# A change to a kernel

A Trainium2 kernel in raw Bass. Each change is traced through the code before it is run; then its result is given, and at the end why.

## The inputs

From the reference program:

~~~python
kernel_name = 'mk_macaron_d2_jaxref_r8_e0b0c8'
~~~

The reference program's inputs, by name, type and shape:

~~~text
L0_attn_x: float32 [4, 512, 128]
L0_attn_wq: float32 [128, 128]
L0_attn_wk: float32 [128, 128]
L0_attn_wv: float32 [128, 128]
L0_attn_out_w: float32 [128, 128]
L0_attn_out_b: float32 [128]
L0_ffn_q_node_w: float32 [15, 128]
L0_ffn_q_node_b: float32 [15]
L0_ffn_q_w1: float32 [16, 128, 64]
L0_ffn_q_b1: float32 [16, 64]
L0_ffn_q_w2: float32 [16, 64, 128]
L0_ffn_q_b2: float32 [16, 128]
L0_ffn_k_node_w: float32 [15, 128]
L0_ffn_k_node_b: float32 [15]
L0_ffn_k_w1: float32 [16, 128, 64]
L0_ffn_k_b1: float32 [16, 64]
L0_ffn_k_w2: float32 [16, 64, 128]
L0_ffn_k_b2: float32 [16, 128]
L0_ffn_v_node_w: float32 [15, 128]
L0_ffn_v_node_b: float32 [15]
L0_ffn_v_w1: float32 [16, 128, 64]
L0_ffn_v_b1: float32 [16, 64]
L0_ffn_v_w2: float32 [16, 64, 128]
L0_ffn_v_b2: float32 [16, 128]
L1_attn_norm_w: float32 [128]
L1_attn_W_in: float32 [128, 512]
L1_attn_conv_w: float32 [256, 4]
L1_attn_conv_b: float32 [256]
L1_attn_W_x: float32 [256, 96]
L1_attn_W_dt: float32 [64, 256]
L1_attn_b_dt: float32 [256]
L1_attn_A_log: float32 [256, 16]
L1_attn_D: float32 [256]
L1_attn_W_out: float32 [256, 128]
L1_ffn_gate_w: float32 [8, 128]
L1_ffn_gate_bias: float32 [8]
L1_ffn_w1: float32 [8, 256, 128]
L1_ffn_w2: float32 [8, 128, 256]
L1_ffn_w3: float32 [8, 256, 128]
L1_ffn_sw1: float32 [256, 128]
L1_ffn_sw2: float32 [128, 256]
L1_ffn_sw3: float32 [256, 128]
~~~

## The kernel

This version passes the check below. Parts that the changes do not touch are left out, as marked.

~~~python
from contextlib import ExitStack
import numpy as np
import concourse.bass as bass
from concourse import mybir
F32 = mybir.dt.float32
F32R = mybir.dt.float32r
BF16 = mybir.dt.bfloat16
ALU = mybir.AluOpType
ACT = mybir.ActivationFunctionType
AX_X = mybir.AxisListType.X
P = 128
T = 512
NT = T // P
BATCHES = 4
PAIRS = BATCHES // 2
LEAVES, LEAF_W, TREES = 16, 64, 3
M1 = LEAVES * LEAF_W // P
STEPS = TREES * M1
EXPERTS, MLPS = 8, 9
MSTEPS = MLPS * 2
HEADS, DH, SLOTS = 16, 8, 6
NSTATE, NHALF = 16, 2
EPS = 1e-5
LEAF_SCALE = float(np.float32(1.0) / np.sqrt(P).astype(np.float32))
HEAD_SCALE = float(1.0 / np.sqrt(np.float32(DH)))
LAYERS = ["ffn", "mha", "ffn", "moe", "mamba", "moe"]
UNITS = [(kind, batch) for kind in LAYERS for batch in range(2)]
COUNT = {kind: sum(1 for u in UNITS if u[0] == kind) for kind in LAYERS}
COUNT["unit"], COUNT["pair"] = len(UNITS), 1
PART_RUNS = [(0, 3, 0), (3, 2, 1), (5, 1, 2)]
QUADS = HEADS // 4
# ... lines 32 to 35 left out
def heads_plan():
# ... lines 37 to 41 left out
    for step in range(NS2):
        at = [int(early + rate * (step + n)) for n in range(2)]
        plan[step] = jobs[at[0]:at[1]]
        if step % STEPS_4 == 5 and step > STEPS_4:
            plan[step].append(("rows", step // STEPS_4 - 1))
    plan[NS2] = [("rows", QUADS - 1)]
    return plan
HEADS_PLAN = heads_plan()
RING_OF_4 = len(HEADS_PLAN[-1]) - 8
HEADS_JOBS = [job for step in sorted(HEADS_PLAN) for job in HEADS_PLAN[step]]
DVE_STAGES = {0: "stats", 2: "rows", 4: "rms", 6: "low", 8: "first", 10: "second", 12: "third",
              14: "fourth", 15: "ranks", 16: "combine", 17: "row"}
POOL_STAGES = {0: "guess", 3: "rms", 8: "exp 0", 9: "exp 1", 10: "exp 2", 11: "exp 3"}
ACT_STAGES = {5: "high", 8: "exp 0"}
PE_STAGES = {4: "turn", 7: "first", 9: "second", 11: "third", 13: "fourth", 18: "weights"}
HEAD_DVE_STAGES = {0: "stats", 2: "rows", 6: "low", 7: "first", 9: "second", 10: "third", 11: "fourth", 12: "k first",
                   14: "k second", 15: "k rest", 16: "k last"}
HEAD_ACT_STAGES = {5: "high", 10: "q 0", 11: "q 1", 12: "q 2", 15: "k 0", 16: "k 1", 17: "k 2"}
HEAD_PE_STAGES = {4: "turn", 7: "first", 9: "second", 12: "k first", 14: "k second"}
FFN_LAG = 7
MOE_LAG = 2
ATTEND_AT = {0: [("values", 0)], 1: [("score", 2), ("turn", 1)], 3: [("turn", 2), ("score", 3)],
             5: [("weigh", 0), ("weigh", 1), ("weigh", 2), ("turn", 3)], 7: [("weigh", 3)]}
EXPS = [f"exp {t}" for t in range(NT)]
HEAD_PARTS = [f"{side} {c}" for side in "qk" for c in range(3)]
HEAD_ROTATIONS = ["first", "second", "k first", "k second"]
HEAD_RESIDUALS = ["third", "fourth", "k rest", "k last"]
HEAD_LAG = 11
def stage_at(table, i, kind):
    late = ("turn", "high", "low")
    if kind == "mha" and table is not POOL_STAGES:
        for own, ahead in ((DVE_STAGES, HEAD_DVE_STAGES), (ACT_STAGES, HEAD_ACT_STAGES), (PE_STAGES, HEAD_PE_STAGES)):
            if table is own:
                return ahead.get(i)
    if kind == "mamba":
        kept = late + ("stats", "rows", "rms", "guess")
        table = {n + 2 * (name in late): name for n, name in table.items() if name in kept}
    return table.get(i)
MAX_ROW = SLOTS * DH
class Signal:
    def __init__(self, sem, kind, per, step=1):
        self.sem, self.kind, self.per, self.step = sem, kind, per, step
        self.made = 0
    def by(self, instruction):
        self.made += 1
        instruction.then_inc(self.sem, self.step)
    def at(self, k, i):
        assert 0 <= k * self.per + i and i < self.per and k < COUNT[self.kind]
        return (k * self.per + i + 1) * self.step
    def whole(self):
        assert self.made == self.per * COUNT[self.kind], (self.made, self.per, self.kind)
def program(nc, A, out):
    with ExitStack() as ctx:
        def sb(name, shape, dt=F32, stack=ctx):
            return stack.enter_context(nc.sbuf_tensor(name, shape, dt))
        def sem(name):
            return ctx.enter_context(nc.semaphore(name))
        bank = ctx.enter_context(nc.psum_tensor("bank", [P, 8, T], F32))
        fw1 = [sb(f"fw1_{s}", [P, TREES, M1 * P], F32R) for s in "hl"]
        fw2 = [sb(f"fw2_{s}", [P, TREES, M1, P], F32R) for s in "hl"]
        mw = [sb(f"mw_{s}", [P, MLPS, 6, P], F32R) for s in "hl"]
        aw = [sb(f"aw_{s}", [P, 5, P], F32R) for s in "hl"]
        win = [sb(f"win_{s}", [P, 4, P], F32R) for s in "hl"]
        rw = [sb(f"rw_{s}", [P, 96 + EXPERTS], F32R) for s in "hl"]
        biasw = sb("biasw", [P, TREES * (M1 * P + P)], BF16)
        b1w = biasw[:, 0:TREES * M1 * P].rearrange("p (t n) -> p t n", t=TREES)
        b2w = biasw[:, TREES * M1 * P:].rearrange("p (t n) -> p t n", t=TREES)
        owT = sb("owT", [P, P])
        out_b = sb("out_b", [P, P])
        half = sb("half", [P, NT, EXPERTS])
        euler = sb("euler", [P, NT, EXPERTS])
        wx = sb("wx", [P, NHALF, 96])
        wdt = sb("wdt", [64, NHALF, P])
# ... lines 115 to 120 left out
        amat = sb("amat", [P, NHALF, NSTATE])
        gate_b = sb("gate_b", [P, EXPERTS])
        tri = sb("tri", [P, EXPERTS, EXPERTS])
        ident = sb("ident", [P, P])
        cbf = sb("cbf", [P, 3, P], BF16)
# ... lines 126 to 128 left out
        X = sb("X", [P, 2, NT, P])
        xn = sb("xn", [P, 2, NT, P])
        xT = [sb(f"xT_{s}", [P, 2, T], F32R) for s in "hl"]
        R = sb("R", [P, 2, TREES, T], BF16)
        xm = [R[:, p, 0:2, :].rearrange("p a t -> p (a t)").bitcast(F32).rearrange("p (t d) -> p t d", t=NT)
              for p in range(2)]
        cmp = [R[:, p, 1:3, :].rearrange("p a t -> p (a t)").bitcast(F32)
               .rearrange("p (c t a b) -> p c t a b", c=2, t=NT, a=EXPERTS) for p in range(2)]
        dbit = sb("dbit", [96, T], BF16)
        st = sb("st", [P, NT, 6])
        mv = sb("mv", [P, NT, 2])
        small = sb("small", [P, 8, NT])
        preload, y0, ve, y2, rstd, gmax, gsum, grec = (small[:, i, :] for i in range(8))
        gbuf = sb("gbuf", [P, 8, NT, EXPERTS])
        glog, gexp, gsc, gbi, grank, gcmb, gr1, gr2 = (gbuf[:, i] for i in range(8))
        cparts = sb("cparts", [P, NT, 96], BF16)
        s = ExitStack()
        stage_fw1 = sb("stage_fw1", [P, TREES, M1 * P], F32, s)
        stage_fw2 = sb("stage_fw2", [P, TREES, M1, P], F32, s)
        stage_b = sb("stage_b", [P, TREES * (M1 * P + P)], F32, s)
        rest_b = sb("rest_b", [P, TREES * (M1 * P + P)], F32, s)
        stage_m8 = sb("stage_m8", [P, 6 * P], F32, s)
        s.close()
        stage_ma, stage_mb = stage_fw1[:].rearrange("p t n -> p (t n)"), stage_fw2[:].rearrange("p t m d -> p (t m d)")
        spare = R[:].rearrange("p a b t -> p (a b t)").bitcast(F32)
        stage_aw, stage_win, stage_rw = spare[:, 0:640], spare[:, 640:1152], spare[:, 1152:1152 + 96 + EXPERTS]
        mwf = [mw[c][:].rearrange("p e n d -> p (e n d)") for c in range(2)]
        HALF_MW = EXPERTS * 3 * P
        splits = [("fw1_in", [fw1[c][:].rearrange("p t n -> p (t n)") for c in range(2)],
                   stage_fw1[:].rearrange("p t n -> p (t n)")),
                  ("fw2_in", [fw2[c][:].rearrange("p t m d -> p (t m d)") for c in range(2)],
                   stage_fw2[:].rearrange("p t m d -> p (t m d)")),
                  ("small_in", [aw[c][:].rearrange("p n d -> p (n d)") for c in range(2)], stage_aw),
                  ("small_in", [win[c][:].rearrange("p n d -> p (n d)") for c in range(2)], stage_win),
                  ("small_in", [rw[c][:] for c in range(2)], stage_rw),
                  ("small_in", [mwf[c][:, 2 * HALF_MW:] for c in range(2)], stage_m8[:]),
                  ("mwa_in", [mwf[c][:, 0:HALF_MW] for c in range(2)], stage_ma),
                  ("mwb_in", [mwf[c][:, HALF_MW:2 * HALF_MW] for c in range(2)], stage_mb)]
        s = ExitStack()
        f_h = [sb(f"f_h{c}", [P, 4, T], F32R, s) for c in "hl"]
        f_q = [sb(f"f_q{c}", [P, T], F32R, s) for c in "hl"]
        f_k = [sb(f"f_k{c}", [P, T], F32R, s) for c in "hl"]
        f_vT = sb("f_vT", [P, T], F32, s)
        f_v = sb("f_v", [P, NT, P], F32, s)
        f_p = sb("f_p", [P, 2, T], F32, s)
        f_pT = sb("f_pT", [P, NT, T], F32, s)
        f_s = sb("f_s", [P, 5, NT], F32, s)
        s.close()
        s = ExitStack()
        m_sl = sb("m_sl", [P, 2, T], F32, s)
        m_t = sb("m_t", [P, 2, T], F32, s)
        m_h = sb("m_h", [P, 3, T], F32, s)
        m_hh = [sb(f"m_hh{c}", [P, 3, T], F32R, s) for c in "hl"]
        m_yT = sb("m_yT", [P, T], F32, s)
        s.close()
        s = ExitStack()
        a_q = sb("a_q", [P, HEADS // 2, T], BF16, s)
        a_k = sb("a_k", [P, HEADS, T], BF16, s)
        a_v = sb("a_v", [P, NT, HEADS, 32], F32, s)
        a_p = sb("a_p", [P, 4, 2, T], F32, s)
# ... lines 189 to 198 left out
        def a_rot(p):
            return [xn[:, b].rearrange("p t d -> p (t d)") for b in (p, 1 - p)]
# ... lines 201 to 212 left out
        n_bc = sb("n_bc", [96, T], BF16, s)
        n_r = sb("n_r", [96, T], F32, s)
        n_mid = sb("n_mid", [96, T], BF16, s)
        s.close()
        n_cv = n_cor = n_hc
        n_abs, n_u, n_ln, n_low, n_pos = n_db, n_h, n_da, n_cs, n_dtx
        stack_dram = nc.dram_tensor("stack_dram", [2, 2, P // 2, HEADS // 2, T], BF16, kind="Internal").ap()
        max_dram = nc.dram_tensor("max_dram", [QUADS, 12, T], BF16, kind="Internal").ap()
        signals = []
        def sig(name, kind, per, step=1):
            signals.append(Signal(sem(name), kind, per, step))
            return signals[-1]
        arrived = {name: sem(name) for name in ("fw1_in", "bias_in", "fw2_in", "small_in", "mwa_in", "mwb_in")}
        taps_done = sem("taps_done")
        rows_in = sem("rows_in")
        split_done = sem("split_done")
        setup_done = sem("setup_done")
        x_first = sem("x_first")
        x_last = sem("x_last")
        pair_done = sem("pair_done")
        low_done = sem("low_done")
        bias_act = sem("bias_act")
        bias_dve = sem("bias_dve")
        amat_done = sem("amat_done")
        unit_done = sem("unit_done")
# ... lines 238 to 261 left out
        f_lo = sig("f_lo", "ffn", STEPS)
        f_s2 = sig("f_s2", "ffn", STEPS)
        f_evh = sig("f_evh", "ffn", TREES)
        f_evl = sig("f_evl", "ffn", 2)
        f_vtr = sig("f_vtr", "ffn", 1)
        f_vok = sig("f_vok", "ffn", 1)
        f_sco = sig("f_sco", "ffn", NT)
        f_max = sig("f_max", "ffn", NT)
        f_prob = sig("f_prob", "ffn", NT)
        f_ptr = sig("f_ptr", "ffn", NT)
        f_pok = sig("f_pok", "ffn", NT)
        f_pv = sig("f_pv", "ffn", NT)
        m_a = sig("m_a", "moe", MSTEPS)
        m_b = sig("m_b", "moe", MSTEPS)
        m_cr = sig("m_cr", "moe", EXPERTS)
        m_silu = sig("m_silu", "moe", MSTEPS)
        m_ts = sig("m_ts", "moe", 2 * EXPERTS)
        m_hs = sig("m_hs", "moe", MSTEPS)
        m_hi = sig("m_hi", "moe", MSTEPS)
        m_lo = sig("m_lo", "moe", MSTEPS)
        m_s2 = sig("m_s2", "moe", MSTEPS)
        m_y = sig("m_y", "moe", 1)
        m_ytr = sig("m_ytr", "moe", 1)
        m_res = sig("m_res", "moe", 1)
        a_proj = sig("a_proj", "mha", 4)
# ... lines 287 to 290 left out
        a_res = sig("a_res", "mha", 4)
        a_fill = sig("a_fill", "pair", 3)
        a_vok = sig("a_vok", "mha", 1)
        a_wr = sig("a_wr", "mha", 12, 16)
        a_ldq = [sig(f"a_ldq_{n}", "mha", 1, 16) for n in range(2)]
        a_ldk = [sig(f"a_ldk_{n}", "mha", 2, 16) for n in range(2)]
        a_rld = sig("a_rld", "pair", 1, 16)
        a_s1 = sig("a_s1", "mha", QUADS * NS1)
        a_m1 = sig("a_m1", "mha", QUADS * NS1)
# ... lines 300 to 345 left out
        NU = len(UNITS)
        def runs_on(u):
            return UNITS[u] in (("ffn", 0), ("moe", 0))
        def done_before(u):
            return 4 * sum(not runs_on(v) for v in range(u))
        def unit_end(eng, j, u):
            if runs_on(u):
                return
            eng.drain().then_inc(unit_done, 1)
            if u < NU - 1:
                eng.wait_ge(unit_done, done_before(u + 1))
            else:
                eng.wait_ge(pair_done, j + 1)
        def job_bank(i):
            return (4, 5, 2, 3)[i % 4] if i < RING_OF_4 else 4 + i % 2
        def flat(ap):
            return ap.rearrange("p a b -> p (a b)")
# ... lines 363 to 365 left out
        NSMALL = 17
        @block.sync
        def _(sp):
            def load(dst, name, signal, part=slice(None)):
                sp.dma_start(dst, A[name][:, part] if name == "mw" else A[name]).then_inc(arrived[signal], 16)
            load(splits[0][2], "fw1", "fw1_in")
            load(stage_b[:], "bias", "bias_in")
            load(splits[1][2], "fw2", "fw2_in")
            small = [(stage_aw, "aw"), (stage_win, "win"), (stage_rw, "rw")] + \
                    [(t[:], name) for t, name in ((owT, "owT"), (wx, "wx"), (wdt, "wdt"), (wout, "wout"), (col, "col"),
                                                  (amat, "a_log"), (gate_b, "gate_b"), (tri, "tri"), (ident, "ident"),
                                                  (out_b, "out_b"), (cbf, "cbf"), (tree, "tree"), (pick, "pick"))]
            assert len(small) + 1 == NSMALL
            for dst, name in small:
                load(dst, name, "small_in")
            load(stage_m8[:], "mw", "small_in", slice(2 * HALF_MW, None))
            sp.dma_start(X[:, 0], A["x"][0].rearrange("t p d -> p t d")).then_inc(x_first, 16)
            sp.wait_ge(low_done, 1)
            load(stage_ma, "mw", "mwa_in", slice(0, HALF_MW))
            sp.wait_ge(low_done, 2)
            load(stage_mb, "mw", "mwb_in", slice(HALF_MW, 2 * HALF_MW))
            for side, name in enumerate(("q_rows", "k_rows")):
                for odd in range(2):
                    sp.dma_start(stack_dram[side, odd, MAX_ROW:], A[name][:, odd]).then_inc(rows_in, 16)
            sp.wait_ge(rows_in, 64)
            with sp.Fori(0, PAIRS) as j:
                sp.dma_start(X[:, 1], A["x"][bass.ds(j * 2 + 1, 1)].rearrange("o t p d -> p (o t) d")).then_inc(x_in, 16)
                for u, (kind, p) in enumerate(UNITS):
                    k = kth[u]
                    if kind == "mha":
                        if k % 2 == 0:
                            sp.wait_ge(unit_done, done_before(u))
                        else:
                            sp.wait_ge(a_s2.sem, a_s2.at(k - 1, NS2 - 1))
                        sp.wait_ge(a_wr.sem, a_wr.at(k, 11))
                        for n in range(2):
                            pairs = slice(4 * n, 4 * n + 4)
                            a_ldq[n].by(sp.dma_start(a_q[:, pairs], stack_dram[0].rearrange("o r h t -> (o r) h t")[:, pairs]))
                            for odd in range(2):
                                a_ldk[n].by(sp.dma_start(a_k[64 * odd:64 * odd + 64, 8 * n + odd:8 * n + 8:2],
                                                         stack_dram[1, odd][:, pairs]))
                        for quad in range(QUADS):
# ... lines 408 to 410 left out
                            for odd in range(2):
                                r = 64 * odd + MAX_ROW
                                a_mld[quad].by(sp.dma_start(a_q[r:r + 3, 2 * quad:2 * quad + 2],
                                                      max_dram[quad].rearrange("(c h o) t -> o c h t", c=3, o=2)[odd]))
                    if u + 1 < NU and UNITS[u + 1][0] == "mha":
                        k = kth[u + 1]
                        if k == 0:
                            sp.wait_ge(setup_done, 3)
                            a_rld.by(sp.dma_start(rope[:], A["rope"]))
                        for side in range(2):
# ... lines 421 to 441 left out
        def _(pool):
            pool.memset(half[:], -0.5)
            pool.memset(euler[:], float(np.exp(np.float32(1.0))))
            pool.memset(cparts[:], 0.0)
            pool.wait_ge(arrived["small_in"], 16 * NSMALL)
            for c in range(4):
                nc.gpsimd.tensor_scalar(taps[:, c, :], ident[:], conv_w[:, 1, c:c + 1], None, ALU.mult) \
                    .then_inc(taps_done, 1)
                pool.wait_ge(taps_done, c + 1)
            pool.drain().then_inc(setup_done, 1)
            pool.wait_ge(setup_done, 3)
            def prologue(u, stage):
                if u == NU:
# ... lines 455 to 467 left out
            def hand_over(u, i):
                if u + 1 < NU:
                    prologue(u + 1, stage_at(POOL_STAGES, i, UNITS[u + 1][0]))
# ... lines 471 to 512 left out
        def _(act):
            def arrival(signal):
                act.wait_ge(arrived[signal], 16 * (NSMALL if signal == "small_in" else 1))
            def bias_part(first, src):
                bias_rows = biasw[first:P]
                nc.scalar.activation(bias_rows, src[first:P], ACT.Copy).then_inc(bias_act, 1)
            for n, (signal, dst, src) in enumerate(splits):
                arrival(signal)
                nc.scalar.activation(dst[0], src, ACT.Copy).then_inc(split_done, 1)
                if n == 0:
                    arrival("bias_in")
                    bias_part(0, stage_b)
                if n == 1:
# ... lines 526 to 535 left out
            act.wait_ge(bias_act, 3)
            act.drain().then_inc(setup_done, 1)
            act.wait_ge(setup_done, 3)
            def prologue(j, u, stage):
                if u == NU:
# ... lines 541 to 543 left out
                if stage == "high":
                    act.wait_ge(g_tr.sem, g_tr.at(u, 0))
                    g_xh.by(act.activation(xT[0][:, p, :], bank[:, 7, :], ACT.Copy,
                                           scale=norm_w if kind == "mamba" else 1.0))
                if stage == "exp 0" and kind == "moe" and UNITS[u - 1][0] != "moe":
                    act.wait_ge(e_sub.sem, e_sub.at(k, 0))
                    for t in range(NT):
                        e_exp.by(act.activation(gexp[:, t], glog[:, t], ACT.Exp))
                if stage in HEAD_PARTS and kind == "mha":
                    side, c = divmod(HEAD_PARTS.index(stage), 3)
                    if c == 0:
                        act.wait_ge(a_rotd.sem, a_rotd.at(k, side))
                    else:
                        act.wait_ge(a_res.sem, a_res.at(k, 2 * side + c - 1))
                    if side == 1 and c == 0:
                        act.wait_ge(a_wr.sem, a_wr.at(k, 5))
                    a_prt.by(act.activation(a_parts[:, c, :], a_rot(p)[0], ACT.Copy))
            def ffn(j, u, k):
                p = UNITS[u][1]
                for i in range(STEPS + 1):
                    if i < STEPS:
                        act.wait_ge(f_s1.sem, f_s1.at(k, i))
                        if i >= 4 or p == 1:
                            act.wait_ge(f_s2.sem, f_s2.at(k, i - 4))
                        f_hi.by(act.activation(f_h[0][:, i % 4, :], bank[:, i % 3, :], ACT.Relu))
                    hand_over(j, u, i - FFN_LAG * p)
                    if p == 1:
                        if i in (2, 4):
                            copy_pT(j, k - 1, i // 2)
                            probs(j, k - 1, i // 2 + 1)
                        if i == 6:
                            copy_pT(j, k - 1, 3)
                    if i in (11, 19):
                        t = (11, 19).index(i)
                        act.wait_ge(f_s2.sem, f_s2.at(k, M1 * t + M1 - 1))
                        f_evh.by(act.activation((f_q, f_k)[t][0][:], bank[:, 3 + t, :], ACT.Copy))
                    if i in (21, 23):
                        probs(j, k, (i - 21) // 2)
                    if i == 23:
                        copy_pT(j, k, 0)
                act.wait_ge(f_s2.sem, f_s2.at(k, STEPS - 1))
                f_evh.by(act.activation(f_vT[:], bank[:, 3, :], ACT.Copy))
                if p == 0:
                    return
# ... lines 588 to 592 left out
            def probs(j, k, qt):
                act.wait_ge(f_max.sem, f_max.at(k, qt))
                if qt >= 2:
                    act.wait_ge(f_ptr.sem, f_ptr.at(k, qt - 2))
                f_prob.by(act.activation(f_p[:, qt % 2, :], bank[:, 5, :], ACT.Exp, bias=f_s[:, 1, qt:qt + 1],
                                         scale=LEAF_SCALE, accum_out=f_s[:, 2, qt:qt + 1]))
            def copy_pT(j, k, qt):
                act.wait_ge(f_ptr.sem, f_ptr.at(k, qt))
                f_pok.by(act.activation(f_pT[:, :, qt * P:(qt + 1) * P],
                                        bank[:, 6, :].rearrange("p (t q) -> p t q", t=NT), ACT.Copy))
            def moe(j, u, k):
                p = UNITS[u][1]
                for i in range(MSTEPS + 1):
                    if i < MSTEPS:
                        act.wait_ge(m_a.sem, m_a.at(k, i))
                        if i >= 2:
                            act.wait_ge(m_ts.sem, m_ts.at(k, i - 2))
                        elif p == 1:
                            act.wait_ge(m_hs.sem, m_hs.at(k, i - 2))
                        m_silu.by(act.activation(m_sl[:, i % 2, :], bank[:, i % 2, :], ACT.Silu))
                    if i >= 1:
                        act.wait_ge(m_hs.sem, m_hs.at(k, i - 1))
                        if i - 1 >= 3 or p == 1:
                            act.wait_ge(m_s2.sem, m_s2.at(k, i - 4))
                        m_hi.by(act.activation(m_hh[0][:, (i - 1) % 3, :], m_h[:, (i - 1) % 3, :], ACT.Copy))
                    hand_over(j, u, i - MOE_LAG * p)
                act.wait_ge(m_s2.sem, m_s2.at(k, MSTEPS - 1))
                m_y.by(act.activation(m_yT[:], bank[:, 6, :], ACT.Copy))
# ... lines 621 to 641 left out
            def max_rows(k, quad):
                act.wait_ge(a_mtr.sem, a_mtr.at(k, quad))
                if quad >= 1:
                    act.wait_ge(a_mwr.sem, a_mwr.at(k, quad - 1))
                b = job_bank(HEADS_JOBS.index(("turn", quad)))
                a_mok.by(act.activation(a_mT, bank[0:12, b, 0:T // 2].bitcast(BF16), ACT.Copy))
            def heads_out(k, g):
                act.wait_ge(a_pv.sem, a_pv.at(k, NT * g + NT - 1))
                if g >= 1:
                    act.wait_ge(a_otr.sem, a_otr.at(k, g - 1))
                a_osb.by(act.activation(a_o[:], bank[:, 6, :], ACT.Copy))
# ... lines 653 to 690 left out
            def hand_over(j, u, i):
                if u + 1 < NU:
                    prologue(j, u + 1, stage_at(ACT_STAGES, i, UNITS[u + 1][0]))
# ... lines 694 to 700 left out
        def _(dve):
            V = nc.vector
            for n, (_, dst, src) in enumerate(splits):
                dve.wait_ge(split_done, n + 1)
                V.tensor_tensor(dst[1], src, dst[0].bitcast(F32), ALU.subtract).then_inc(low_done, 1)
                if n == 0:
                    dve.wait_ge(bias_act, 1)
                    V.tensor_tensor(rest_b[64:128, :], stage_b[64:128, :], biasw[64:128, :], ALU.subtract) \
                        .then_inc(bias_dve, 1)
                if n == 1:
                    dve.wait_ge(bias_act, 2)
                    V.tensor_tensor(rest_b[96:128, :], rest_b[96:128, :], biasw[96:128, :], ALU.subtract) \
                        .then_inc(bias_dve, 1)
            dve.wait_ge(low_done, len(splits))
            dve.wait_ge(bias_dve, 2)
            V.memset(ve, 1.0).then_inc(setup_done, 1)
            dve.wait_ge(setup_done, 3)
            steps = [0]
            def step(j, ins):
                steps[0] += 1
                ins.then_inc(dve_step, 1)
                dve.wait_ge(dve_step, steps[0])
            def newton(j):
                step(j, V.tensor_tensor(y2, y0, y0, ALU.mult))
                step(j, V.tensor_tensor(y2, y2, ve, ALU.mult))
                step(j, V.tensor_scalar(y2, y2, -0.5, 1.5, ALU.mult, ALU.add))
                step(j, V.tensor_tensor(rstd, y2, y0, ALU.mult))
            def stats(j, src):
                for t in range(NT):
                    ins = V.bn_stats(st[:, t, :], src[:, t, :])
                step(j, ins)
                for t in range(NT):
                    ins = V.bn_aggr(mv[:, t, :], st[:, t, :])
                step(j, ins)
            def prologue(j, u, stage):
# ... lines 736 to 778 left out
                if kind == "mha":
                    if stage in HEAD_ROTATIONS:
                        rotate(j, k, p, *divmod(HEAD_ROTATIONS.index(stage), 2))
                    if stage in HEAD_RESIDUALS:
                        residual(k, p, *divmod(HEAD_RESIDUALS.index(stage), 2))
                if kind == "moe":
                    if stage == "first":
                        dve.wait_ge(e_log.sem, e_log.at(k, 0))
                        raw = bank[:, 7, 0:NT * EXPERTS].rearrange("p (t e) -> p t e", t=NT)
                        step(j, V.tensor_reduce(gmax, raw, AX_X, ALU.max))
                        e_sub.by(V.tensor_tensor(glog, raw, per_token(gmax), ALU.subtract))
                    if stage == "fourth":
                        dve.wait_ge(e_exp.sem, e_exp.at(k, NT - 1))
# ... lines 792 to 799 left out
            def per_token(v):
                return v.unsqueeze(2).to_broadcast([P, NT, EXPERTS])
            def scores(j):
                step(j, V.tensor_reduce(gsum, gexp, AX_X, ALU.add))
                step(j, V.reciprocal(grec, gsum))
                step(j, V.tensor_tensor(gsc, gexp, per_token(grec), ALU.mult))
                step(j, V.tensor_tensor(gbi, gsc, gate_b[:].unsqueeze(1).to_broadcast([P, NT, EXPERTS]), ALU.add))
            def ranks(j, cmp):
                full = [P, NT, EXPERTS, EXPERTS]
                other = gbi.unsqueeze(2).to_broadcast(full)
                own = gbi.unsqueeze(3).to_broadcast(full)
                V.tensor_tensor(cmp[:, 0], other, own, ALU.is_gt)
                step(j, V.tensor_tensor(cmp[:, 1], other, own, ALU.is_equal))
                step(j, V.tensor_tensor(cmp[:, 1], cmp[:, 1], tri[:].unsqueeze(1).to_broadcast(full), ALU.mult))
                step(j, V.tensor_tensor(cmp[:, 0], cmp[:, 0], cmp[:, 1], ALU.add))
                step(j, V.tensor_reduce(grank, cmp[:, 0], AX_X, ALU.add))
            def combine(j):
                step(j, V.scalar_tensor_tensor(gcmb, grank, 1.5, gsc, ALU.is_lt, ALU.mult))
                step(j, V.tensor_copy(cparts[:, :, 0:8], gcmb))
                step(j, V.tensor_tensor(gr1, gcmb, cparts[:, :, 0:8], ALU.subtract))
                step(j, V.tensor_copy(cparts[:, :, 32:40], gr1))
                step(j, V.tensor_tensor(gr2, gr1, cparts[:, :, 32:40], ALU.subtract))
                e_prt.by(V.tensor_copy(cparts[:, :, 64:72], gr2))
            def add_rows(j, p, src, scale=1.0):
                return V.scalar_tensor_tensor(flat(X[:, p]), src, scale, flat(X[:, p]), ALU.mult, ALU.add)
            def ffn(j, u, k, p):
                for i in range(STEPS):
                    dve.wait_ge(f_hi.sem, f_hi.at(k, i))
                    f_lo.by(V.scalar_tensor_tensor(f_h[1][:, i % 4, :], bank[:, i % 3, :], 0.0,
                                                   f_h[0][:, i % 4, :].bitcast(F32), ALU.max, ALU.subtract))
                    if p == 1:
                        if i == 0:
                            rows_of_v(k - 1)
                        if i in (1, 3):
                            score_max(j, k - 1, 2 + i // 2)
                        if i == 7:
                            weighted(j, k - 1, 0)
                    hand_over(j, u, i - FFN_LAG * p)
                    if i in (11, 19):
                        t = (11, 19).index(i)
                        dve.wait_ge(f_evh.sem, f_evh.at(k, t))
                        f_evl.by(V.tensor_tensor((f_q, f_k)[t][1][:], bank[:, 3 + t, :], (f_q, f_k)[t][0][:].bitcast(F32),
                                                 ALU.subtract))
                    if i in (20, 22):
                        score_max(j, k, (i - 20) // 2)
# ... lines 845 to 851 left out
            def rows_of_v(k):
                dve.wait_ge(f_vtr.sem, f_vtr.at(k, 0))
                f_vok.by(V.tensor_copy(f_v[:], bank[:, 3, :].rearrange("p (t d) -> p t d", t=NT)))
            def weighted(j, k, p):
                dve.wait_ge(f_prob.sem, f_prob.at(k, 3))
                step(j, V.reciprocal(f_s[:, 3, :], f_s[:, 2, :]))
                step(j, V.tensor_scalar(f_s[:, 4, :], f_s[:, 3, :], 0.5, None, ALU.mult))
                dve.wait_ge(f_pv.sem, f_pv.at(k, NT - 1))
                for qt in range(NT):
                    ins = V.scalar_tensor_tensor(X[:, p, qt, :], bank[:, 4, qt * P:(qt + 1) * P], f_s[:, 4, qt:qt + 1],
                                                 X[:, p, qt, :], ALU.mult, ALU.add)
                step(j, ins)
            def score_max(j, k, qt):
                dve.wait_ge(f_sco.sem, f_sco.at(k, qt))
                step(j, V.tensor_reduce(f_s[:, 0, qt:qt + 1], bank[:, 5, :], AX_X, ALU.max))
                f_max.by(V.tensor_scalar(f_s[:, 1, qt:qt + 1], f_s[:, 0, qt:qt + 1], -LEAF_SCALE, None, ALU.mult))
            def moe(j, u, k, p):
                for i in range(MSTEPS):
                    e = i // 2
                    dve.wait_ge(m_b.sem, m_b.at(k, i))
                    dve.wait_ge(m_silu.sem, m_silu.at(k, i))
                    if i >= 3 or p == 1:
                        dve.wait_ge(m_lo.sem, m_lo.at(k, i - 3))
                    if e < EXPERTS:
                        m_ts.by(V.tensor_tensor(m_t[:, i % 2, :], m_sl[:, i % 2, :], bank[:, 2 + i % 2, :], ALU.mult))
                        dve.wait_ge(m_ts.sem, m_ts.at(k, i))
                        dve.wait_ge(m_cr.sem, m_cr.at(k, e))
                        m_hs.by(V.tensor_tensor(m_h[:, i % 3, :], m_t[:, i % 2, :], bank[:, 4 + e % 2, :], ALU.mult))
                    else:
                        m_hs.by(V.tensor_tensor(m_h[:, i % 3, :], m_sl[:, i % 2, :], bank[:, 2 + i % 2, :], ALU.mult))
                    if i == 1 and p == 1:
                        mixed(j, k - 1, 0)
                    hand_over(j, u, i - MOE_LAG * p)
                if p == 1:
                    mixed(j, k, p)
            def mixed(j, k, p):
                dve.wait_ge(m_ytr.sem, m_ytr.at(k, 0))
                m_res.by(add_rows(j, p, bank[:, 7, :], 0.5))
                dve.wait_ge(m_res.sem, m_res.at(k, 0))
# ... lines 891 to 908 left out
            def normalise(j, k, g):
                dve.wait_ge(a_otr.sem, a_otr.at(k, g))
                if g >= 1:
                    dve.wait_ge(a_norm.sem, a_norm.at(k, g - 1))
                src = bank[:, job_bank(HEADS_JOBS.index(("rows", g))), :].rearrange("p (t c w) -> p t c w", t=NT, c=4)
                step(j, V.reciprocal(a_rec[:], src[:, :, :, DH]))
                a_norm.by(V.tensor_tensor(a_rows[:, :, 32 * g:32 * g + 32].rearrange("p t (c d) -> p t c d", d=DH),
                                          src[:, :, :, 0:DH], a_rec[:].unsqueeze(3).to_broadcast([P, NT, 4, DH]),
                                          ALU.mult))
            def rotate(j, k, p, side, c):
                dve.wait_ge(a_rld.sem, a_rld.at(0, 0))
                dve.wait_ge(a_proj.sem, a_proj.at(k, 2 * side + c))
                if side == 1:
                    dve.wait_ge(a_prt.sem, a_prt.at(k, 2))
                full, other = a_rot(p)
                a_took.by(V.scalar_tensor_tensor((full, other)[c], bank[:, 7, :], HEAD_SCALE if side == 0 else 1.0,
                                                 rope[:, c, :], ALU.mult, ALU.mult))
                if c == 1:
                    dve.wait_ge(a_took.sem, a_took.at(k, 2 * side + 1))
                    a_rotd.by(V.tensor_tensor(full, full, other, ALU.add))
            def residual(k, p, side, c):
                dve.wait_ge(a_prt.sem, a_prt.at(k, 3 * side + c))
                a_res.by(V.tensor_tensor(a_rot(p)[0], a_rot(p)[0], a_parts[:, c, :], ALU.subtract))
            def head_job(j, k, job, n):
                if job == "rows":
                    normalise(j, k, n)
                if job == "slot":
                    quad, (qt, h0, nh) = n // NS1, SLOTS_4[n % NS1]
                    w = (qt + 1) * P
                    dve.wait_ge(a_s1.sem, a_s1.at(k, n))
                    src = bank[:, job_bank(HEADS_JOBS.index((job, n))), 0:nh * w].rearrange("p (h w) -> p h w", w=w)
                    a_m1.by(V.tensor_reduce(a_mx[:, quad, qt, h0:h0 + nh], src, AX_X, ALU.max, negate=True))
                    if n % NS1 == NS1 - 1:
                        max_parts(j, k, quad)
            def max_parts(j, k, quad):
                dve.wait_ge(a_m1.sem, a_m1.at(k, quad * NS1 + NS1 - 1))
                step(j, V.tensor_copy(a_mp[:, quad, :, 0, :], a_mx[:, quad]))
                step(j, V.tensor_tensor(a_mr[:], a_mx[:, quad], a_mp[:, quad, :, 0, :], ALU.subtract))
                step(j, V.tensor_copy(a_mp[:, quad, :, 1, :], a_mr[:]))
                step(j, V.tensor_tensor(a_mx[:, quad], a_mr[:], a_mp[:, quad, :, 1, :], ALU.subtract))
                a_mpt.by(V.tensor_copy(a_mp[:, quad, :, 2, :], a_mx[:, quad]))
# ... lines 950 to 1008 left out
            def hand_over(j, u, i):
                if u + 1 < NU:
                    prologue(j, u + 1, stage_at(DVE_STAGES, i, UNITS[u + 1][0]))
# ... lines 1012 to 1019 left out
        def _(pe):
            mm = nc.tensor.matmul
            pe.wait_ge(setup_done, 3)
            def product(dst, w, x, start=True, stop=True):
                mm(dst, w[0], x[0], start=start, stop=False)
                mm(dst, w[0], x[1], start=False, stop=False)
                return mm(dst, w[1], x[0], start=False, stop=stop)
            def xs(p):
                return [xT[0][:, p, :], xT[1][:, p, :]]
            def rows(dst, src, idn):
                for t in range(NT):
                    ins = nc.tensor.transpose(dst(t), src(t), idn)
                return ins
            def back(b, src):
                return rows(lambda t: bank[:, b, t * P:(t + 1) * P], lambda t: src[:, t * P:(t + 1) * P], ident[:])
# ... lines 1035 to 1073 left out
            def ready(j, u):
                kind, p = UNITS[u]
                pe.wait_ge(g_xl.sem, g_xl.at(u, 0))
            def ffn(j, u, k, p):
# ... lines 1078 to 1080 left out
                for i in range(STEPS + 2):
# ... lines 1082 to 1088 left out
                    if i >= 2:
# ... lines 1090 to 1093 left out
                        if i2 == 2 * M1:
                            pe.wait_ge(f_evl.sem, f_evl.at(k, 0))
                        if i2 == 0 and p == 1:
                            pe.wait_ge(f_vok.sem, f_vok.at(k - 1, 0))
                        if m == 0:
                            mm(acc, b2w[:, t, :], R[:, p, t, :], start=True, stop=False)
                        f_s2.by(product(acc, [fw2[c][:, t, m, :] for c in range(2)],
                                        [f_h[c][:, i2 % 4, :] for c in range(2)], start=False, stop=m == M1 - 1))
                    if p == 1 and i < FFN_LAG + 1:
                        attend(j, k - 1, ATTEND_AT.get(i, ()))
                    hand_over(j, u, i - FFN_LAG * p)
# ... lines 1105 to 1110 left out
            def attend(j, k, items):
                for what, qt in items:
                    if what == "values":
                        pe.wait_ge(f_evh.sem, f_evh.at(k, 2))
                        f_vtr.by(back(3, f_vT))
                    else:
                        {"score": score, "turn": turn, "weigh": weigh}[what](j, k, qt)
            def score(j, k, qt):
                if qt == 0:
                    pe.wait_ge(f_evl.sem, f_evl.at(k, 1))
                else:
                    pe.wait_ge(f_prob.sem, f_prob.at(k, qt - 1))
                f_sco.by(product(bank[:, 5, :], [f_q[c][:, qt * P:(qt + 1) * P] for c in range(2)],
                                 [f_k[c][:] for c in range(2)]))
            def turn(j, k, qt):
                pe.wait_ge(f_prob.sem, f_prob.at(k, qt))
                if qt:
                    pe.wait_ge(f_pok.sem, f_pok.at(k, qt - 1))
                f_ptr.by(rows(lambda t: bank[:, 6, t * P:(t + 1) * P],
                              lambda t: f_p[:, qt % 2, t * P:(t + 1) * P], ident[:]))
            def weigh(j, k, qt):
                pe.wait_ge(f_pok.sem, f_pok.at(k, qt))
                pe.wait_ge(f_vok.sem, f_vok.at(k, 0))
                for kt in range(NT):
                    ins = mm(bank[:, 4, qt * P:(qt + 1) * P], f_pT[:, kt, qt * P:(qt + 1) * P], f_v[:, kt, :],
                             start=kt == 0, stop=kt == NT - 1)
                f_pv.by(ins)
            def moe(j, u, k, p):
                x = xs(p)
                ready(j, u)
                for i in range(MSTEPS + 3):
                    if i < MSTEPS:
                        e, m = divmod(i, 2)
                        if i >= 2:
                            pe.wait_ge(m_ts.sem, m_ts.at(k, i - 2))
                        elif p == 1:
                            pe.wait_ge(m_hs.sem, m_hs.at(k, i - 2))
                        m_a.by(product(bank[:, i % 2, :], [mw[c][:, e, m, :] for c in range(2)], x))
                        m_b.by(product(bank[:, 2 + i % 2, :], [mw[c][:, e, 2 + m, :] for c in range(2)], x))
                        if m == 0 and e < EXPERTS:
                            if e == 0:
                                pe.wait_ge(e_row.sem, e_row.at(k, 0))
                            if e >= 2:
                                pe.wait_ge(m_hs.sem, m_hs.at(k, i - 3))
                            m_cr.by(mm(bank[:, 4 + e % 2, :], pick[:, e:e + 1].to_broadcast([96, P]), R[0:96, p, 0, :],
                                       start=True, stop=True))
                    if i >= 3:
                        i2 = i - 3
                        e, m = divmod(i2, 2)
                        pe.wait_ge(m_lo.sem, m_lo.at(k, i2))
                        if i2 == 0 and p == 1:
                            pe.wait_ge(m_y.sem, m_y.at(k - 1, 0))
                        m_s2.by(product(bank[:, 6, :], [mw[c][:, e, 4 + m, :] for c in range(2)],
                                        [m_hh[c][:, i2 % 3, :] for c in range(2)], start=i2 == 0, stop=i2 == MSTEPS - 1))
                    hand_over(j, u, i - MOE_LAG * p)
                    if i == 1 and p == 1:
                        rows_of_y(k - 1)
                if p == 1:
                    rows_of_y(k)
            def rows_of_y(k):
                pe.wait_ge(m_y.sem, m_y.at(k, 0))
                m_ytr.by(back(7, m_yT))
# ... lines 1173 to 1225 left out
            def rows_of_half(k, n):
                pe.wait_ge(a_ldq[n].sem, a_ldq[n].at(k, 0))
                pe.wait_ge(a_ldk[n].sem, a_ldk[n].at(k, 1))
            def bank_free(k, i):
                if i < RING_OF_4:
                    i -= 2
                if i >= 2:
                    job, n = HEADS_JOBS[i - 2]
                    signal = {"slot": a_m1, "turn": a_mok, "rows": a_norm}[job]
                    pe.wait_ge(signal.sem, signal.at(k, n))
# ... lines 1236 to 1300 left out
            def hand_over(j, u, i):
                if u + 1 < NU:
                    prologue(j, u + 1, stage_at(PE_STAGES, i, UNITS[u + 1][0]))
# ... lines 1304 to 1348 left out
    def parts(v):
        got = []
        for _ in range(3):
            got.append(v.astype(bf).astype(f))
            v = v - got[-1]
        return got
# ... lines 1355 to 1365 left out
    def by_parity(rows):
        return rows.reshape(16, HEADS // 2, 2, T).transpose(0, 2, 1, 3).astype(bf)
# ... lines 1368 to 1374 left out
    def zeros(*shape):
        return np.zeros(shape, f)
# ... lines 1377 to 1393 left out
    mw = zeros(P, MLPS, 6, P)
# ... lines 1395 to 1411 left out
    for at, name in ((13, "conv_b"), (15, "b_dt"), (17, "D")):
        col[:, at:at + 2] = a[f"L1_attn_{name}"].reshape(NHALF, P).T
    d["gate_b"] = np.broadcast_to(a["L1_ffn_gate_bias"], (P, EXPERTS))
    d.update(fw1=fw1.reshape(P, -1), fw2=fw2.reshape(P, -1), bias=bias, rw=rw, col=col, mw=mw.reshape(P, -1))
    d["aw"], d["win"] = d["aw"].reshape(P, -1), d["win"].reshape(P, -1)
    return d
def kernel(**inputs):
# ... lines 1419 to 1424 left out
    for name, a in layouts({n: _np.asarray(v) for n, v in inputs.items()}).items():
        a = _np.ascontiguousarray(a)
        arrays[f"in_{name}_dram"] = a
        args[name] = nc.dram_tensor(f"in_{name}_dram", a.shape, _mybir.dt.from_np(a.dtype), kind="ExternalInput").ap()
    out = nc.dram_tensor("out_dram", (BATCHES, NT, P, P), F32, kind="ExternalOutput").ap()
# ... lines 1430 to 1433 left out
~~~

## The check

Each version is built for the chip and then run in the instruction-level simulator with its race detector on. The run must end, and the outputs must be finite and agree with the reference within bounds. A version can fail by a data race, a semaphore race, a deadlock, NaN or inf, wrong values, a read of memory that it has not written, or a refusal by the build. The simulator fills memory that was never written with NaN and refuses most reads of bytes that still belong to an earlier tile. The race detector takes semaphore waits and drains, with what follows from them, as order. Queue order serves between TensorE's matmuls and transposes, except in the row-tile case below; on another engine it does not order a compute instruction's write after an earlier compute instruction's read, whatever the distance. It also counts as data races, when nothing orders them, two engines on one PSUM bank and 32-partition quadrant, reads included; two matmuls from different row tiles of one tiling mode into one bank and quadrant; and two Pool instructions in which different Q7 cores both read or both write the same 16 partitions, the cores being counted from each operand's start partition. A wait on an engine's compute instruction covers its earlier compute instructions. Most reads of SBUF or PSUM bytes last written under another tensor's name are refused, padding included.

## Change 1, to the kernel above

~~~diff
--- before.py
+++ after.py
@@ -59,6 +59,7 @@
 HEAD_ACT_STAGES = {5: "high", 10: "q 0", 11: "q 1", 12: "q 2", 15: "k 0", 16: "k 1", 17: "k 2"}
 HEAD_PE_STAGES = {4: "turn", 7: "first", 9: "second", 12: "k first", 14: "k second"}
 FFN_LAG = 7
+SPLIT_AT = (1, list(range(8, 24, 2))[:EXPERTS])
 MOE_LAG = 2
 ATTEND_AT = {0: [("values", 0)], 1: [("score", 2), ("turn", 1)], 3: [("turn", 2), ("score", 3)],
              5: [("weigh", 0), ("weigh", 1), ("weigh", 2), ("turn", 3)], 7: [("weigh", 3)]}
@@ -149,11 +150,10 @@
         rest_b = sb("rest_b", [P, TREES * (M1 * P + P)], F32, s)
         stage_m8 = sb("stage_m8", [P, 6 * P], F32, s)
         s.close()
-        stage_ma, stage_mb = stage_fw1[:].rearrange("p t n -> p (t n)"), stage_fw2[:].rearrange("p t m d -> p (t m d)")
         spare = R[:].rearrange("p a b t -> p (a b t)").bitcast(F32)
         stage_aw, stage_win, stage_rw = spare[:, 0:640], spare[:, 640:1152], spare[:, 1152:1152 + 96 + EXPERTS]
         mwf = [mw[c][:].rearrange("p e n d -> p (e n d)") for c in range(2)]
-        HALF_MW = EXPERTS * 3 * P
+        ROUTED = EXPERTS * 6 * P
         splits = [("fw1_in", [fw1[c][:].rearrange("p t n -> p (t n)") for c in range(2)],
                    stage_fw1[:].rearrange("p t n -> p (t n)")),
                   ("fw2_in", [fw2[c][:].rearrange("p t m d -> p (t m d)") for c in range(2)],
@@ -161,9 +161,7 @@
                   ("small_in", [aw[c][:].rearrange("p n d -> p (n d)") for c in range(2)], stage_aw),
                   ("small_in", [win[c][:].rearrange("p n d -> p (n d)") for c in range(2)], stage_win),
                   ("small_in", [rw[c][:] for c in range(2)], stage_rw),
-                  ("small_in", [mwf[c][:, 2 * HALF_MW:] for c in range(2)], stage_m8[:]),
-                  ("mwa_in", [mwf[c][:, 0:HALF_MW] for c in range(2)], stage_ma),
-                  ("mwb_in", [mwf[c][:, HALF_MW:2 * HALF_MW] for c in range(2)], stage_mb)]
+                  ("small_in", [mwf[c][:, ROUTED:] for c in range(2)], stage_m8[:])]
         s = ExitStack()
         f_h = [sb(f"f_h{c}", [P, 4, T], F32R, s) for c in "hl"]
         f_q = [sb(f"f_q{c}", [P, T], F32R, s) for c in "hl"]
@@ -173,6 +171,7 @@
         f_p = sb("f_p", [P, 2, T], F32, s)
         f_pT = sb("f_pT", [P, NT, T], F32, s)
         f_s = sb("f_s", [P, 5, NT], F32, s)
+        w_stage = sb("w_stage", [P, 2, 6 * P], F32, s)
         s.close()
         s = ExitStack()
         m_sl = sb("m_sl", [P, 2, T], F32, s)
@@ -222,7 +221,7 @@
         def sig(name, kind, per, step=1):
             signals.append(Signal(sem(name), kind, per, step))
             return signals[-1]
-        arrived = {name: sem(name) for name in ("fw1_in", "bias_in", "fw2_in", "small_in", "mwa_in", "mwb_in")}
+        arrived = {name: sem(name) for name in ("fw1_in", "bias_in", "fw2_in", "small_in")}
         taps_done = sem("taps_done")
         rows_in = sem("rows_in")
         split_done = sem("split_done")
@@ -271,6 +270,9 @@
         f_ptr = sig("f_ptr", "ffn", NT)
         f_pok = sig("f_pok", "ffn", NT)
         f_pv = sig("f_pv", "ffn", NT)
+        w_in = [sig(f"w_in_{n}", "pair", EXPERTS // 2, 16) for n in range(2)]
+        w_hi = sig("w_hi", "pair", EXPERTS)
+        w_lo = sig("w_lo", "pair", EXPERTS)
         m_a = sig("m_a", "moe", MSTEPS)
         m_b = sig("m_b", "moe", MSTEPS)
         m_cr = sig("m_cr", "moe", EXPERTS)
@@ -378,18 +380,18 @@
             assert len(small) + 1 == NSMALL
             for dst, name in small:
                 load(dst, name, "small_in")
-            load(stage_m8[:], "mw", "small_in", slice(2 * HALF_MW, None))
+            load(stage_m8[:], "mw", "small_in", slice(ROUTED, None))
             sp.dma_start(X[:, 0], A["x"][0].rearrange("t p d -> p t d")).then_inc(x_first, 16)
-            sp.wait_ge(low_done, 1)
-            load(stage_ma, "mw", "mwa_in", slice(0, HALF_MW))
-            sp.wait_ge(low_done, 2)
-            load(stage_mb, "mw", "mwb_in", slice(HALF_MW, 2 * HALF_MW))
             for side, name in enumerate(("q_rows", "k_rows")):
                 for odd in range(2):
                     sp.dma_start(stack_dram[side, odd, MAX_ROW:], A[name][:, odd]).then_inc(rows_in, 16)
             sp.wait_ge(rows_in, 64)
             with sp.Fori(0, PAIRS) as j:
                 sp.dma_start(X[:, 1], A["x"][bass.ds(j * 2 + 1, 1)].rearrange("o t p d -> p (o t) d")).then_inc(x_in, 16)
+                for e in range(EXPERTS):
+                    if e >= 2:
+                        sp.wait_ge(w_lo.sem, w_lo.at(0, e - 2))
+                    w_in[e % 2].by(sp.dma_start(w_stage[:, e % 2], A["mw"][:, e * 6 * P:(e + 1) * 6 * P]))
                 for u, (kind, p) in enumerate(UNITS):
                     k = kth[u]
                     if kind == "mha":
@@ -566,6 +568,10 @@
                         if i >= 4 or p == 1:
                             act.wait_ge(f_s2.sem, f_s2.at(k, i - 4))
                         f_hi.by(act.activation(f_h[0][:, i % 4, :], bank[:, i % 3, :], ACT.Relu))
+                    if k == SPLIT_AT[0] and i in SPLIT_AT[1]:
+                        e = SPLIT_AT[1].index(i)
+                        act.wait_ge(w_in[e % 2].sem, w_in[e % 2].at(0, e // 2))
+                        w_hi.by(act.activation(mwf[0][:, e * 6 * P:(e + 1) * 6 * P], w_stage[:, e % 2], ACT.Copy))
                     hand_over(j, u, i - FFN_LAG * p)
                     if p == 1:
                         if i in (2, 4):
@@ -827,6 +833,11 @@
                     dve.wait_ge(f_hi.sem, f_hi.at(k, i))
                     f_lo.by(V.scalar_tensor_tensor(f_h[1][:, i % 4, :], bank[:, i % 3, :], 0.0,
                                                    f_h[0][:, i % 4, :].bitcast(F32), ALU.max, ALU.subtract))
+                    if k == SPLIT_AT[0] and i - 1 in SPLIT_AT[1]:
+                        e = SPLIT_AT[1].index(i - 1)
+                        dve.wait_ge(w_hi.sem, w_hi.at(0, e))
+                        w_lo.by(V.tensor_tensor(mwf[1][:, e * 6 * P:(e + 1) * 6 * P], w_stage[:, e % 2],
+                                                mwf[0][:, e * 6 * P:(e + 1) * 6 * P].bitcast(F32), ALU.subtract))
                     if p == 1:
                         if i == 0:
                             rows_of_v(k - 1)
@@ -1138,6 +1149,8 @@
             def moe(j, u, k, p):
                 x = xs(p)
                 ready(j, u)
+                if k == 0:
+                    pe.wait_ge(w_lo.sem, w_lo.at(0, EXPERTS - 1))
                 for i in range(MSTEPS + 3):
                     if i < MSTEPS:
                         e, m = divmod(i, 2)
~~~

### Trace

1. The diff, hunk by hunk.
 - `SPLIT_AT = (1, list(range(8, 24, 2))[:EXPERTS])`: a new constant, giving ffn index 1 and steps 8, 10, ..., 22.
 - `stage_ma`, `stage_mb` and `HALF_MW` go; `ROUTED = EXPERTS * 6 * P` comes in. `splits` falls from 8 entries to 6.
 - `w_stage`, [P, 2, 768] F32, is added at the end of the ffn overlay stack.
 - The semaphores `mwa_in` and `mwb_in` go; `w_in` (two, step 16, 4 each), `w_hi` and `w_lo` (8 each, kind "pair") are added.
 - SP: the two `wait_ge(low_done, ...)` and their loads go. At the top of the pair loop, eight DMAs into `w_stage` are added.
 - ACT `ffn`: copies `w_stage` to `mwf[0]`. DVE `ffn`: subtracts into `mwf[1]`. PE `moe`: waits on `w_lo` when k == 0.

2. Slices. `HALF_MW` was 8*3*128 = 3072, so `2 * HALF_MW` = 6144, and `ROUTED` = 8*6*128 = 6144. The `stage_m8` load and split keep their 768 columns. Expert e takes columns 768e to 768e+767, and e = 7 ends at 6144. Together with `stage_m8` this covers all 9*768 = 6912 columns of `mw`.

3. Do the shorter `splits` break a count? DVE does `dve.wait_ge(low_done, len(splits))`, now 6, and makes six `low_done` increments, one per entry. ACT makes six `split_done` increments and DVE waits for n + 1 up to 6. `NSMALL` = 17 still matches 16 entries plus `stage_m8`. These counts close.

4. Step indices on ACT and DVE. The ffn units have k = 0, 1 (units 0, 1) and 2, 3 (units 4, 5), so k == 1 is unit 1. ACT at i = 8 handles e = 0, at i = 14 e = 3, at i = 22 e = 7; its range reaches 24. DVE handles e at i - 1 = 8 + 2e: i = 9, 15 and 23, and `range(STEPS)` ends at 23. All eight are made on both engines, matching `per` = EXPERTS. `w_in[0]` gets e = 0, 2, 4, 6 and `w_in[1]` gets e = 1, 3, 5, 7, four each, as declared.

5. Can the chain SP, ACT, DVE lock up? SP's DMA for e waits for `w_lo.at(0, e - 2)`, made by DVE at step 9 + 2(e - 2) = 2e + 5. ACT needs e at step 2e + 8, after its own `f_hi` for steps up to 2e + 8. DVE at 2e + 5 needs only `f_hi` 2e + 5 and `w_hi` e - 2, which ACT made at step 2e + 4. For e = 7: DVE step 19, ACT step 22. No cycle in the printed lines. SP stays in this loop until DVE step 19 of unit 1; its x_in DMA was issued first, and the mha prefetch for unit 2 follows.

6. Is a semaphore shared by two DMAs in flight? e and e + 2 use the same `w_in`. The DMA e + 2 waits for `w_lo` of e, which follows `w_hi` of e, which followed ACT's wait for the full 16 of e. So waits for 16, 32, 48, 64 are each met by one set of increments. The same chain orders the slot's reads by ACT and DVE before its refill. The DVE read comes after its wait on `w_hi`, which itself follows the arrival. Order closed for e >= 2.

7. The writes into `mw` and their readers. PE `moe` at k == 0 waits for `w_lo.at(0, EXPERTS - 1)` = 8. DVE's eighth subtraction was after its wait for `w_hi` = 8, so both halves are covered. The operands are fp32 SBUF copies and subtractions rounded to F32R, the same forms as `splits` uses. On pair 1 the rewrite comes late in unit 1; how the pair end resets semaphores is in left-out lines, though `unit_end` waits for `pair_done`.

8. Where does `w_stage` lie? All stacks `s` start at the same place: after `s.close()` on the staging stack, nothing is allocated from `ctx` before the ffn stack opens. Bytes per partition in the ffn stack before `w_stage`: `f_h` 2*8192 = 16384; `f_q` 4096; `f_k` 4096; `f_vT` 2048; `f_v` 2048; `f_p` 4096; `f_pT` 8192; `f_s` 80. Total 41040. `w_stage` takes 6144, so it spans 41040 to 47184, with slight alignment shift possible.

9. What did the staging stack put there? `stage_fw1` is 3*1024*4 = 12288, ending at 12288; `stage_fw2` ends at 24576; `stage_b` is 3456*4 = 13824, ending at 38400; `rest_b` runs from 38400 to 52224; `stage_m8` ends at 55296. So `w_stage` lies wholly inside `rest_b`, with over 2 KiB of margin below and about 5 KiB above; padding does not alter that. The overlay does not grow past 55296, so space is not the concern.

10. Who uses `rest_b`, and when? DVE, at n == 0: `V.tensor_tensor(rest_b[64:128, :], stage_b[64:128, :], ...)` after `bias_act` reaches 1. At n == 1: it reads and writes `rest_b[96:128, :]`, after `bias_act` reaches 2. ACT's remaining `bias_part` calls are in left-out lines and are not needed here. Partitions 64 to 127, all columns, are thus written by DVE.

11. What orders the first DMAs into `w_stage` after that? For e = 0 and e = 1 the guard `if e >= 2` skips the wait. The SP waits ahead of them are now only `sp.wait_ge(rows_in, 64)`, met by SP's own four row DMAs into DRAM. The deleted lines `sp.wait_ge(low_done, 1)` and `sp.wait_ge(low_done, 2)` were SP's only printed link to DVE and ACT before the loop. Even `setup_done` is not waited for until the rope load, later. Nothing printed ties the DMAs to `bias_dve`, `bias_act` or `setup_done`.

12. Could some dependence come through the data? `rows_in` proves nothing about DVE's or ACT's work on `rest_b`. The Trainium skill's DMA page says nothing orders DMAs across the engines except a completion semaphore waited on, and here the other party is a compute engine anyway. The DVE write of `rest_b` and the DMA write of `w_stage[:, 0]` and `[:, 1]` touch partitions 64 to 127, bytes 41040 to 47184, unordered. In e = 0, bytes 41040 to 44112 already suffice.

13. Other outcomes. If the DMA lands between DVE's two operations, DVE's read of `rest_b` would meet bytes written under another name; if late, values come out right. That depends on timing, whereas the missing order holds on every schedule. On units after 1, `w_stage` bytes pass to the mha overlay behind `unit_done`, since unit 1 is not `runs_on`.

14. Weighing: the split pipeline, counts, deadlock and `moe` wait hold up. The fault is the unguarded first two DMAs into `w_stage`, which overlay `rest_b` while DVE's setup works there. The forecast is a data race in SBUF, with a refused read as a lesser possibility.

Verdict before the run: it fails with a data race (chance of passing: 4 in 100).

### Result

The version failed with a data race.

~~~text
RaceCondition: Single-core race (core 0)
WRITE(w_stage) without proper synchronization with prior op READ(rest_b) which is Activation instruction #4, but this WRITE is only synchronized with Activation instructions through #0. The current op is SDMA packets on HWDGE queue of SP (qSPDynamicHW) engines 0,1,2,3,4,5,6,7,8,9,10,11,12,13,14,15 (#26 on engine 0).
Prior Instruction I-726 : ACT Activation wait:S[bias_dve]>=1 out=[dt.bfloat16@biasw_set+221184:[[3456, 64], [1, 3456]]] in=[dt.float32@rest_b_set+221184:[[3456, 64], [1, 3456]], 0, 1, 0] func=ActivationFunctionType.Copy  update:S[bias_act]++1
Current Instruction I-92 :  SP DMACopy out=[dt.float32@w_stage_set:[[1536, 128], [1, 768]]] in=[dt.float32@in_mw_dram_set:[[6912, 128], [1, 768]]] queue=qSPDynamicHW mode=Copy oob_is_err=True cce_op=AluOpType.bypass single_packet=False ant_dge_precooked=True  update:S[w_in_0]+=16
~~~

## Trying a fix

Step 11 found it; the message's prior party is ACT's I-726, reading `rest_b` from partition 64 (221184 = 64*3456), where step 10 weighed DVE. I-92 is SP's first `w_stage` DMA. SP must wait once for ACT's and DVE's setup to end; `setup_done` at 3 supplies that.

~~~diff
--- before.py
+++ after.py
@@ -387,4 +387,5 @@
                     sp.dma_start(stack_dram[side, odd, MAX_ROW:], A[name][:, odd]).then_inc(rows_in, 16)
             sp.wait_ge(rows_in, 64)
+            sp.wait_ge(setup_done, 3)
             with sp.Fori(0, PAIRS) as j:
                 sp.dma_start(X[:, 1], A["x"][bass.ds(j * 2 + 1, 1)].rearrange("o t p d -> p (o t) d")).then_inc(x_in, 16)
~~~

`setup_done` reaches 3 only after ACT's drain behind `bias_act` 3, DVE's `memset` behind `bias_dve` 2 and Pool's drain, so every use of `rest_b` precedes both first DMAs. All loads that setup needs are issued earlier, so no cycle forms. The count is already waited for inside the loop. The remaining risk is the second pair, whose first DMAs likely rest on the left-out pair end, or an overlay fault that this race hid. Chance of passing: 88 in 100.

The patched version deadlocked.

~~~text
DeadlockException: Deadlock detected!
simulate(): machine quiescent with 35 timeline(s) still parked — deadlock:
  core 0 I-102: parked on SemWait { wait: SyncWait { sync_type: semaphore, id: 155, ant_name: Some("w_lo"), wait_mode: sem_ge_imm, wait_value: Some(4), wait_reg: None }, receive_overhead_ns: 0 }
  core 0 I-2401: parked on SemWait { wait: SyncWait { sync_type: semaphore, id: 181, ant_name: Some("a_rld"), wait_mode: sem_ge_imm, wait_value: Some(16), wait_reg: None }, receive_overhead_ns: 11 }
  core 0 I-245: parked on SemWait { wait: SyncWait { sync_type: semaphore, id: 115, ant_name: Some("unit_done"), wait_mode: sem_ge_imm, wait_value: Some(4), wait_reg: None }, receive_overhead_ns: 35 }
  core 0 I-247: parked on DeviceAcquire { device: Engine { engine: Pool, component: WAIT_STAGE }, role: OTHER, parts: DeviceParts { mask: 65535, mode: 0 } }
[cut]
~~~

### A second try, on top of the first

The run no longer shows the race, but a fault it hid: step 5 missed the hand-over. I-102 is parked on `w_lo` 4, SP's wait for e = 5. DVE makes that fourth `w_lo` at step 15 of unit 1. At step 14 it calls `hand_over` with 14 - 7 = 7, whose head stage "first" calls `rotate`, which waits for `a_rld` 16. SP issues that rope load only after its loop over all experts: a cycle. `SPLIT_AT` set it off. ACT's step 22 has a like wait on `a_wr`. The list is cut. Every `w_lo` that SP waits for must come before DVE needs a later SP load. Unit 0 (ffn k = 0) prepares only another ffn, whose `X[:, 1]` load is issued before the loop, so moving the split there also clears `a_wr`.

~~~diff
--- before.py
+++ after.py
@@ -60,5 +60,5 @@
 HEAD_PE_STAGES = {4: "turn", 7: "first", 9: "second", 12: "k first", 14: "k second"}
 FFN_LAG = 7
-SPLIT_AT = (1, list(range(8, 24, 2))[:EXPERTS])
+SPLIT_AT = (0, list(range(8, 24, 2))[:EXPERTS])
 MOE_LAG = 2
 ATTEND_AT = {0: [("values", 0)], 1: [("score", 2), ("turn", 1)], 3: [("turn", 2), ("score", 3)],
~~~

With k = 0 the steps 8 to 23 still give eight `w_hi` and eight `w_lo`, all in unit 0, so SP leaves its loop before unit 1 needs the rope or row loads. `w_stage` keeps its own bytes beside the ffn buffers, and `moe` still waits for 8. The rewrite of `mw` in the second pair comes earlier, yet still after `pair_done`. What remains is a left-out wait in unit 0 or at the pair end. Chance of passing: 87 in 100.

The patched version passed the check.

The run confirms that both faults are gone in the simulator, though the patched version was not run on a chip. The patch cures them and keeps the streamed split. It gives up SP's early start: the `X[:, 1]` load now also waits for setup, though it does not touch `rest_b`; the wait could stand below that load. The split now overlaps unit 0, not unit 1. No run tested the `SPLIT_AT` hunk without the wait. The second try is wrong to count ACT's `a_wr` wait as something that had to be cleared: it stands in the `hand_over` of step 22, after ACT's copy for e = 7, while SP's last `w_lo` wait is for 6, made at DVE's step 19. Only the wait on `a_rld` closed the printed cycle. That SP's first two `w_stage` DMAs of the second pair come after the last use of the overlay rests on the left-out pair end, and is borne out only by the passing run.

## Why change 1 failed

The deciding rule is the check's: a DMA's write must be ordered, through semaphore waits or drains and what follows from them, after another engine's earlier access to the same bytes. The Trainium skill's page on DMA gives a completion semaphore as the ordering that an author has between dependent DMAs. `rows_in` is such a semaphore, and it orders nothing after ACT's read of `rest_b`.

The parent kernel had no such early DMA: its two late loads reused `stage_fw1` and `stage_fw2` behind `low_done` waits.

The second fault follows from program order. SP issues its loads in the order of the code, so a load behind a wait cannot be what the other engine needs before it meets that wait.

A chip has the same hole in the failing version: a DMA landing before ACT's read would corrupt the bias parts, and a late DVE write would corrupt staged weights. No run shows whether a chip's timing would expose it.

The trace in hindsight. Steps 8 to 12 decided it: the overlay sums and the unguarded first two DMAs. Step 5's finding of no cycle is false, and so is step 14's statement that the deadlock question holds up. The lines that close the cycle, `hand_over`, `rotate` and the rope load, are all printed; step 5 followed only `f_hi`, `w_hi` and `w_lo`, and noted that the mha prefetch comes later without asking who waits for it.

The trace argued from DVE's accesses to `rest_b`. The message names ACT's read instead, one of the calls that step 10 set aside as being in left-out lines; the overlapping bytes and the missing order are the same. Step 7 left the pair-end semaphore reset open. The first run stopped before it, and the patched version passed with that reset as it was. Step 13's possible refused read follows from the same missing order, which the patched version's wait removes.

To carry over. When a change puts a DMA target into an overlay over setup staging buffers, add up the byte ranges and find the wait on the issuing queue that covers every engine's last use of the old buffer, especially for first trips that skip the ring wait. When it also makes that queue wait for another engine's progress, follow every wait that this engine, and any engine it depends on, meets before that progress, hand-over steps included, and look for one on a load that the queue issues later.
